# A change to a kernel

A Trainium2 kernel in Tile. Each change is traced through the code before it is run; then its result is given, and at the end why.

## The inputs

From the reference program:

~~~python
kernel_name = 'mk_flamingo_gated_d2_seqx_r4_0fbf85'
~~~

The reference program's inputs, by name, type and shape:

~~~text
x: float32 [4, 512, 256]
ctx_1024: float32 [4, 512, 256]
g_xattn: float32 [2]
g_ffn: float32 [2]
L0_xattn_Wq: float32 [256, 256]
L0_xattn_bq: float32 [256]
L0_xattn_Wk: float32 [256, 256]
L0_xattn_bk: float32 [256]
L0_xattn_Wv: float32 [256, 256]
L0_xattn_bv: float32 [256]
L0_xattn_Wo: float32 [256, 256]
L0_xattn_bo: float32 [256]
L0_ffn_W1: float32 [1024, 256]
L0_ffn_b1: float32 [1024]
L0_ffn_W2: float32 [256, 1024]
L0_ffn_b2: float32 [256]
L1_xattn_Wq: float32 [256, 256]
L1_xattn_Wk: float32 [256, 256]
L1_xattn_Wv: float32 [256, 256]
L1_ffn_W_router: float32 [256, 4]
L1_ffn_W1: float32 [4, 256, 1024]
L1_ffn_b1: float32 [4, 1024]
L1_ffn_Wo: float32 [1024, 256]
L1_ffn_bo: float32 [256]
L1_ffn_ln_gamma: float32 [256]
L1_ffn_ln_beta: float32 [256]
~~~

## The kernel

This version passes the check below. Parts that the changes do not touch are left out, as marked.

~~~python
from contextlib import ExitStack
import numpy as np
import concourse.bass as bass
import concourse.tile as tile
from concourse import mybir
from concourse.bass import ts
from concourse.masks import make_identity
from concourse._compat import with_exitstack
F32 = mybir.dt.float32
U32 = mybir.dt.uint32
AF = mybir.ActivationFunctionType
ALU = mybir.AluOpType
AX = mybir.AxisListType
PSUM = bass.MemoryType.PSUM
ET = mybir.EngineType
P = 128
B, S, D = 4, 512, 256
H, DK = 16, 16
NT = S // P
NC = D // P
HG = 4
HP = 32
VW = DK + 1
FF, NF = 1024, 8
NE = 4
SCALE = 1.0 / np.sqrt(DK)
DECAY = 0.1
TT = B * NT
T_FULL = 9
T_ALL = TT + NE - 1
LEAD = 6
SLOT = 3.1
SPARE = (DK, 0)
@with_exitstack
def flamingo_kernel(ctx: ExitStack, tc: tile.TileContext, t: dict, out: bass.AP):
# ... lines 36 to 39 left out
    const = ctx.enter_context(tc.tile_pool(name="const", bufs=1))
    wts = ctx.enter_context(tc.tile_pool(name="wts", bufs=2))
    dram = ctx.enter_context(tc.tile_pool(name="dram", bufs=1, space=bass.MemoryType.DRAM))
    sml = ctx.enter_context(tc.tile_pool(name="sml", bufs=4))
    ps = ctx.enter_context(tc.tile_pool(name="ps", bufs=8, space=PSUM))
    def bank_psum(name):
        return ps.tile([P, 512], F32, tag="bank", name=name)
    x = [const.tile([P, NT, D], F32, tag=f"x{b}", name=f"x{b}") for b in range(B)]
    cT = [const.tile([P, NC, S], F32, tag=f"cT{b}", name=f"cT{b}") for b in range(B)]
    def load_x(b):
        nc.sync.dma_start(out=x[b], in_=t["x"][b].rearrange("(n p) d -> p n d", p=P))
    def load_c(b, eng):
        eng.dma_start(out=cT[b], in_=t["ctxT"][b].rearrange("(c p) s -> p c s", p=P))
    def load_attn(layer):
        got = {}
        for src in ("wk", "wv", "wq"):
            w = const.tile([P, NC, D], F32, tag=src, name=f"{src}{layer}")
            nc.sync.dma_start(out=w, in_=t[f"{src}{layer}"].rearrange("(c p) f -> p c f", p=P))
            got[src] = w
        return got
    cols = const.tile([P, 3 * NC + 2 + 4 * NT], F32, tag="cols", name="cols")
# ... lines 61 to 68 left out
    gates = const.tile([P, 4], F32, tag="gates", name="gates")
# ... lines 70 to 72 left out
    rows = const.tile([P, 5, D], F32, tag="rows", name="rows")
    nc.sync.dma_start(out=rows, in_=t["rows"].partition_broadcast(P))
    bo0, b20, bo1, gam1, bet1 = (rows[:, i, :] for i in range(5))
    wo0 = const.tile([P, NC, D], F32, tag="wo0", name="wo0")
    nc.sync.dma_start(out=wo0, in_=t["wo0"].rearrange("(c p) f -> p c f", p=P))
    b10 = const.tile([P, NF], F32, tag="b10", name="b10")
    nc.sync.dma_start(out=b10, in_=t["b10"])
    def weight_place(name):
        return wts.tile([P, NC * FF + NF], F32, tag="wff", name=name)
# ... lines 82 to 89 left out
    wr = const.tile([P, NC, HP], F32, tag="wr", name="wr")
    nc.sync.dma_start(out=wr, in_=t["wr"].rearrange("(c p) e -> p c e", p=P))
    ident = const.tile([P, P], F32, tag="ident", name="ident")
    make_identity(nc, ident)
    power = const.tile([P, NT], F32, tag="power", name="power")
    nc.gpsimd.memset(power, -0.5)
    warm = const.tile([P, 1], F32, tag="warm", name="warm")
    nc.scalar.activation(warm, power[:, 0:1], AF.Exp)
    att = tc.tile_pool(name="att", bufs=2)
    act = att.__enter__()
    kpos = act.tile([P, S], F32, tag="q2", name="kpos")
# ... lines 101 to 103 left out
    bqk = const.tile([P, 2, NC, 2], F32, tag="bqk", name="bqk")
    kext = {}
    def query_key_biases():
        for i in range(2):
            for e in range(2):
                nc.vector.tensor_scalar_mul(bqk[:, i, :, e], qkb[:, i, :], half[:, e : e + 1])
    def key_rows(tt, e, eng):
        kx = wts.tile([P, S], F32, tag="xg", name=f"kx{tt}{e}", bufs=4)
        beta = sml.tile([P, NT], F32, tag="beta", name=f"beta{tt}{e}")
        eng.tensor_scalar(beta, ext[:, e, 1, :], bqk[:, 1, tt, e : e + 1], None, ALU.add)
        for kt in range(NT):
            eng.tensor_scalar(
                kx[:, ts(kt, P)], kpos[:, ts(kt, P)], ext[:, e, 0, kt : kt + 1],
                beta[:, kt : kt + 1], ALU.mult, ALU.add,
            )
        kext[tt, e] = kx
    tok = sml.tile([P, NT], F32, tag="tokpos", name="tokpos", bufs=1)
# ... lines 121 to 123 left out
    m_sb = [[], []]
    def maxima_places(layer):
        for e in range(2):
            m = act.tile([P, NT, HG, HP], F32, tag=f"m{layer}{e}", name=f"m{layer}{e}", bufs=1)
            nc.gpsimd.memset(m, 0.0)
            if layer == 0:
                for n in range(NT):
                    r = SPARE[e] + 1 + n
                    nc.gpsimd.memset(m[:, n, :, r : r + 1], -1.0)
                    nc.gpsimd.tensor_copy(
                        m[:, n, :, r + NT : r + NT + 1],
                        tok[:, n : n + 1].unsqueeze(1).to_broadcast([P, HG, 1]),
                    )
            m_sb[layer].append(m)
    def counting(shape, pattern, base, up, name):
        c = const.tile([P, *shape], F32, tag=name, name=name)
        nc.gpsimd.iota(
            c, pattern=pattern, base=base, channel_multiplier=up,
            allow_small_or_imprecise_dtypes=True,
        )
        return c
    dec = const.tile([P, P], F32, tag="dec", name="dec")
    tg = const.tile([P, 4], F32, tag="tg", name="tg")
    gx0, gx1, gf0, gf1 = (tg[:, i : i + 1] for i in range(4))
# ... lines 148 to 150 left out
    def decay():
        nc.scalar.activation(tg, gates, AF.Tanh)
        nc.scalar.activation(dec, dec, AF.Abs)
        nc.scalar.activation(dec, dec, AF.Exp, scale=-DECAY)
    VC = H * VW + HP - VW
    v_sb = []
    def value_places(i):
        v = act.tile([P, NT, VC + 1], F32, tag=f"v{i}", name=f"v{i}", bufs=1)
        nc.gpsimd.memset(v, 0.0)
        vh = v[:, :, 0 : H * VW].rearrange("p n (h w) -> p n h w", w=VW)
        for n in range(NT):
            nc.gpsimd.memset(vh[:, n, :, DK : DK + 1], 1.0)
        v_sb.append((v, vh))
    kone = const.tile([P, 2], F32, tag="kone", name="kone")
    ones = const.tile([P, P], F32, tag="ones", name="ones")
    before = const.tile([P, P], F32, tag="before", name="before")
    order = const.tile([P, NT, NE], F32, tag="order", name="order")
    made = {}
    count = const.tile([P, TT + 1, NE], F32, tag="count", name="count")
    def other_constants():
        nc.gpsimd.memset(kone, 1.0)
        nc.gpsimd.tensor_tensor(kone, kone, half, ALU.subtract)
        nc.gpsimd.memset(ones, 1.0)
        nc.gpsimd.memset(before, 1.0)
        nc.gpsimd.affine_select(
            before, before, pattern=[[1, P]], base=-1, channel_multiplier=-1,
            compare_op=ALU.is_ge, fill=0.0,
        )
        for e in range(NE):
            nc.gpsimd.memset(order[:, :, e : e + 1], float(NE - e))
        made["from_one"] = counting([P], [[1, P]], 1, 0, "from_one")
        made["tiles_of"] = counting([TT], [[P, TT]], 0, 0, "tiles_of")
        made["token"] = counting([TT], [[P, TT]], 1, 1, "token")
        made["part"] = counting([1], [[0, 1]], 0, 1, "part")
        made["below"] = const.tile([P, NE + 1, NE], F32, tag="below", name="below")
        nc.gpsimd.memset(made["below"], 0.0)
        for e in range(1, NE + 1):
            nc.gpsimd.memset(made["below"][:, e, 0:e], float(P))
        nc.gpsimd.memset(count[:, 0, :], 0.0)
        for row, g in ((b20, gf0), (gam1, gf1), (bet1, gf1)):
            nc.gpsimd.tensor_scalar(row, row, g, None, ALU.mult)
    def output_bias():
        bvm = wts.tile([P, 512], F32, tag="h", name="bvm", bufs=8)[:, 0 : NC * P]
        bvm = bvm.rearrange("p (c m) -> p c m", c=NC)
        nc.gpsimd.tensor_copy(bvm, bvc.unsqueeze(2).to_broadcast([P, NC, P]))
        pb = bank_psum("pbv")[:, 0:D]
        for c in range(NC):
            nc.tensor.matmul(
                pb, lhsT=bvm[:, c, :], rhs=wo0[:, c, :], start=(c == 0), stop=(c == NC - 1)
            )
        nc.vector.tensor_tensor(bo0, bo0, pb, ALU.add)
        nc.gpsimd.tensor_scalar(bo0, bo0, gx0, None, ALU.mult)
    def quantize(flat, name):
        thr = sml.tile([P, 2], F32, tag="qthr", name=f"qthr_{name}")
        part = sml.tile([P, 4], F32, tag="qpart", name=f"qpart_{name}")
        def totals():
            for i in range(4):
                dump = wts.tile([P, 512], F32, tag="h", name=f"abs_{name}{i}", bufs=8)
                nc.scalar.activation(dump, flat[:, ts(i, 512)], AF.Abs, accum_out=part[:, i : i + 1])
        def total():
            nc.vector.tensor_reduce(part[:, 0:1], part, AX.X, ALU.add)
        def limits():
            tot = bank_psum(f"qtot_{name}")
            nc.tensor.matmul(tot[:, 0:1], lhsT=ones, rhs=part[:, 0:1], start=True, stop=True)
            mean = sml.tile([P, 1], F32, tag="qmean", name=f"qmean_{name}")
            nc.vector.tensor_scalar(mean, tot[:, 0:1], 1.0 / (D * FF), 1e-5, ALU.mult, ALU.add)
            nc.vector.tensor_scalar(thr[:, 0:1], mean, 0.5, None, ALU.mult)
            nc.vector.tensor_scalar(thr[:, 1:2], mean, -0.5, None, ALU.mult)
        negs = {}
        def under(i):
            def run():
                negs[i] = wts.tile([P, 512], F32, tag="h", name=f"neg_{name}{i}", bufs=8)
                nc.gpsimd.tensor_scalar(negs[i], flat[:, ts(i, 512)], thr[:, 1:2], None, ALU.is_lt)
            return run
        def over(i):
            def run():
                w = flat[:, ts(i, 512)]
                nc.vector.scalar_tensor_tensor(w, w, thr[:, 0:1], negs[i], ALU.is_gt, ALU.subtract)
            return run
# ... lines 230 to 234 left out
    def layernorm(src, dst, eps, name, eng=None, sums=False, meanwhile=None):
        mv = sml.tile([P, NT, 2], F32, tag="mv", name=f"mv_{name}")
        var, rstd, fix, off = (
            sml.tile([P, NT], F32, tag=v, name=f"{v}_{name}") for v in ("var", "rstd", "fix", "off")
        )
        def half_stats(n0):
            for n in range(n0, n0 + NT // 2):
                st = sml.tile([P, 6], F32, tag="st", name=f"st_{name}{n}")
                nc.vector.bn_stats(st, src[:, n, :])
                nc.vector.bn_aggr(mv[:, n, :], st)
        def sum_stats():
            tot = sml.tile([P, 2, NT], F32, tag="tot", name=f"tot_{name}", bufs=1)
            dump = wts.tile([P, D], F32, tag="h", name=f"dump_{name}", bufs=8)
            for n in range(NT):
                nc.scalar.activation(dump, src[:, n, :], AF.Identity, accum_out=tot[:, 0, n : n + 1])
            nc.gpsimd.tensor_scalar(off, tot[:, 0, :], -1.0 / D, None, ALU.mult)
            for n in range(NT):
                nc.scalar.activation(
                    dump, src[:, n, :], AF.Square, bias=off[:, n : n + 1],
                    accum_out=tot[:, 1, n : n + 1],
                )
            nc.gpsimd.tensor_scalar(var, tot[:, 1, :], 1.0 / D, eps, ALU.mult, ALU.add)
        def deviations():
            if not sums:
                (nc.vector if meanwhile else nc.gpsimd).tensor_scalar(
                    var, mv[:, :, 1], eps, None, ALU.add
                )
            nc.gpsimd.tensor_tensor(rstd, var, power, ALU.pow)
            if meanwhile:
                meanwhile()
            g = nc.vector if meanwhile else nc.gpsimd
            g.tensor_tensor(fix, rstd, rstd, ALU.mult)
            g.tensor_tensor(fix, fix, var, ALU.mult)
            g.tensor_scalar(fix, fix, -0.5, 1.5, ALU.mult, ALU.add)
            g.tensor_tensor(rstd, rstd, fix, ALU.mult)
            if eng is None:
                if not sums:
                    nc.gpsimd.tensor_scalar(off, mv[:, :, 0], -1.0, None, ALU.mult)
                nc.gpsimd.tensor_tensor(off, off, rstd, ALU.mult)
        def first():
            if not sums:
                half_stats(0)
        def second():
            sum_stats() if sums else half_stats(NT // 2)
            deviations()
        def rows_(dst=dst):
            for n in range(NT):
                r = rstd[:, n : n + 1]
                if eng is None:
                    nc.scalar.activation(
                        dst[:, n, :], src[:, n, :], AF.Identity, bias=off[:, n : n + 1], scale=r
                    )
                else:
                    eng.tensor_scalar(
                        dst[:, n, :], src[:, n, :], mv[:, n, 0:1], r, ALU.subtract, ALU.mult
                    )
        return first, second, rows_
    def transposed(src, dst, name, alone=False):
        for c in range(NC):
            pt = bank_psum(f"pt_{name}{c}")
            for n in range(NT):
                nc.tensor.transpose(pt[:, ts(n, P)], src[:, n, ts(c, P)], ident)
            (nc.scalar.copy if alone or c == 0 else nc.vector.tensor_copy)(dst[:, c, :], pt)
    def residual(b, n0, operand, chunks, w, g, name):
        py = bank_psum(f"py_{name}{n0}").rearrange("p (j d) -> p j d", d=D)
        for n in range(2):
            for c in range(chunks):
                nc.tensor.matmul(
                    py[:, n, :], lhsT=operand(c, n0 + n), rhs=w[:, c, :],
                    start=(c == 0), stop=(c == chunks - 1),
                )
        xs = x[b][:, n0 : n0 + 2, :]
        nc.vector.scalar_tensor_tensor(xs, py, g, xs, ALU.mult, ALU.add)
    groups = [(layer, b, g // 2, g % 2) for layer in range(2) for b in range(B) for g in range(4)]
    xTs, qs, ks, q2s, pos, os_ = {}, {}, {}, {}, {}, {}
    ps_exp = {}
    def prepare(layer, b, eng=None, meanwhile=None):
        nm = f"a{layer}_{b}"
        st = {}
        def stats():
            st["xn"] = act.tile([P, NT, D], F32, tag="xn", name=f"xn_{nm}")
            first, st["more"], st["rows"] = layernorm(
                x[b], st["xn"], 1e-5, nm, eng, (layer, b) == (0, 1), meanwhile
            )
            first()
        def more_stats():
            st["more"]()
        def norm():
            st["rows"]()
        def turn():
            xTs[layer, b] = act.tile([P, NC, S], F32, tag="xT", name=f"xT_{nm}", bufs=3)
            transposed(st["xn"], xTs[layer, b], nm, layer == 0 and b > 0)
        def values(n0):
            def run():
                wv = attn_w[layer]["wv"]
                vh = v_sb[b % 2][1]
                pv = bank_psum(f"pv{nm}{n0}")
                for n in range(2):
                    for c in range(NC):
                        nc.tensor.matmul(
                            pv[:, ts(n, D)], lhsT=cT[b][:, c, ts(n0 + n, P)], rhs=wv[:, c, :],
                            start=(c == 0), stop=(c == NC - 1),
                        )
                if layer == 0:
                    nc.scalar.copy(
                        vh[:, n0 : n0 + 2, :, 0:DK], pv.rearrange("p (n h d) -> p n h d", n=2, d=DK)
                    )
                    return
                for n in range(2):
                    to = vh[:, n0 + n, :, 0:DK]
                    of = pv[:, ts(n, D)].rearrange("p (h d) -> p h d", d=DK)
                    if n == 0:
                        nc.scalar.activation(to, of, AF.Relu)
                    else:
                        nc.vector.tensor_scalar(to, of, 0.0, None, ALU.max)
            return run
        return (
            [(stats, 0, 0), (more_stats, 0, 1), (norm, 0, 1), (turn, 0.9, 1)],
            [(values(0), 1.75, 0), (values(2), 1.75, 0)],
        )
    def project(layer, b, tt):
        nm = f"{layer}_{b}{tt}"
        def product(w, src, name):
            pp = bank_psum(f"{name}{nm}")
            for c in range(NC):
                nc.tensor.matmul(
                    pp, lhsT=attn_w[layer][w][:, c, ts(tt, P)], rhs=src[:, c, :],
                    start=(c == 0), stop=(c == NC - 1),
                )
            return pp
        def key_half(pk, e):
            k = act.tile([P, S], F32, tag="k", name=f"k{nm}{e}", bufs=5)
            h = half[:, e : e + 1]
            if layer == 0:
                nc.vector.scalar_tensor_tensor(k, pk, h, kext[tt, e], ALU.mult, ALU.add)
            elif e == 0:
                nc.scalar.activation(k, pk, AF.Relu, bias=kone[:, e : e + 1], scale=h)
            else:
                nc.vector.tensor_scalar(k, pk, h, kone[:, e : e + 1], ALU.mult, ALU.max)
            ks[layer, b, tt, e] = k
        def keys(between=None):
            pk = product("wk", cT[b], "pk")
            if between:
                between()
                key_half(pk, 0)
                return lambda: key_half(pk, 1)
            for e in range(2):
                key_half(pk, e)
        def queries():
            pq = product("wq", xTs[layer, b], "pq")
            for e in range(2):
                q = act.tile([P, S], F32, tag="q", name=f"q{nm}{e}", bufs=4)
                h = half[:, e : e + 1]
                if layer == 0:
                    nc.scalar.activation(q, pq, AF.Identity, bias=bqk[:, 0, tt, e : e + 1], scale=h)
                elif e == 0:
                    nc.scalar.activation(q, pq, AF.Relu, scale=h)
                else:
                    nc.vector.tensor_scalar(q, pq, h, 0.0, ALU.mult, ALU.max)
                qs[layer, b, tt, e] = q
        return [(keys, 1.75, 1), (queries, 1.75, 0)]
    def score(out_, lhs, rhs, i, n):
        r = slice(i * HP, (i + 1) * HP)
        nc.tensor.matmul(out_, lhsT=lhs[r, ts(n, P)], rhs=rhs[r, :], start=True, stop=True)
    def maxima(v, pair):
        g = groups[v // NT]
        n = v % NT
        pm = [bank_psum(f"pm{v}{pair}{i}") for i in range(2)]
        for i in range(2):
            score(pm[i], qs[g], ks[g], 2 * pair + i, n)
        m = m_sb[g[0]][g[3]]
        r = SPARE[g[3]]
        def drain():
            for i in range(2):
                nc.vector.tensor_reduce(m[:, n, 2 * pair + i, r : r + 1], pm[i], AX.X, ALU.max)
        return drain
    def weights(u, pair):
        g = groups[u // NT]
        kt = u % NT
        psc = [bank_psum(f"psc{u}{pair}{i}") for i in range(2)]
        for i in range(2):
            score(psc[i], ks[g], q2s[g], 2 * pair + i, kt)
        def drain():
            p = act.tile([P, 2, S], F32, tag="p", name=f"p{u}{pair}", bufs=10)
            for i in range(2):
                nc.scalar.activation(p[:, i, :], psc[i], AF.Exp, scale=SCALE)
            if g[0] == 0:
                d = p[:, :, ts(kt, P)]
                nc.gpsimd.tensor_tensor(d, d, dec.unsqueeze(1).to_broadcast([P, 2, P]), ALU.mult)
            ps_exp[u, pair] = p
        return drain
    def scores(u, vs):
        ms = [(maxima, v, pair) for v in vs for pair in range(2)]
        ws = [(weights, u, 1 - pair) for pair in range(2)] if 0 <= u < n_units else []
        while ms or ws:
            if ms and ws:
                quad = [ms.pop(0), ws.pop(0)]
            else:
                left = ms or ws
                quad = [left.pop(0), left.pop(0)]
            for drain in [f(w, pair) for f, w, pair in quad]:
                drain()
    def weighted(s):
        layer, b, tt, e = groups[s]
        po = bank_psum(f"po{s}")
        for kt in range(NT):
            for i in range(HG):
                c0 = (8 * tt + 2 * i + e) * VW
                nc.tensor.matmul(
                    po[i * HP : (i + 1) * HP, :], lhsT=v_sb[b % 2][0][:, kt, c0 : c0 + HP],
                    rhs=ps_exp[NT * s + kt, i // 2][:, i % 2, :],
                    start=(kt == 0), stop=(kt == NT - 1),
                )
        pos[s] = act.tile([P, S], F32, tag="oT", name=f"oT{s}")
        nc.scalar.copy(pos[s], po)
    def turned(shifted, divided):
        if shifted is not None:
            g = groups[shifted]
            m = m_sb[g[0]][g[3]]
            pm = bank_psum(f"pmT{shifted}")
            for n in range(NT):
                nc.tensor.transpose(pm[:, ts(n, P)], m[:, n].rearrange("p h w -> p (h w)"), ident)
            q2s[g] = act.tile([P, S], F32, tag="q2", name=f"q2_{shifted}")
            nc.vector.tensor_tensor(q2s[g], qs[g], pm, ALU.subtract)
        if divided is not None:
            layer, b, tt, e = groups[divided]
            pn = bank_psum(f"pn{divided}")
            for n in range(NT):
                nc.tensor.transpose(pn[:, ts(n, P)], pos[divided][:, ts(n, P)], ident)
            pn = pn.rearrange("p (n h w) -> p n h w", h=HG, w=HP)
            rec = sml.tile([P, NT, HG], F32, tag="rec", name=f"rec{divided}")
            nc.vector.reciprocal(rec, pn[:, :, :, DK])
            if layer == 1:
                nc.vector.tensor_scalar_mul(rec, rec, gx1)
            if (tt, e) == (0, 0):
                os_[layer, b] = act.tile([P, NT, D], F32, tag="o", name=f"o{layer}_{b}")
            ov = os_[layer, b].rearrange("p n (t i e d) -> p n t i e d", t=NC, i=HG, e=2)
            nc.vector.tensor_tensor(
                ov[:, :, tt, :, e, :], pn[:, :, :, 0:DK],
                rec.unsqueeze(3).to_broadcast([P, NT, HG, DK]), ALU.mult,
            )
            if layer == 1:
                eng = nc.vector if b >= B - 2 and (tt, e) == (1, 1) else nc.gpsimd
                xv = x[b].rearrange("p n (t i e d) -> p n t i e d", t=NC, i=HG, e=2)[:, :, tt, :, e, :]
                eng.tensor_tensor(xv, xv, ov[:, :, tt, :, e, :], ALU.add)
    def ffn0(b):
        st = {}
        def turn_o():
            st["oT"] = act.tile([P, NC, S], F32, tag="xT", name=f"oTT{b}", bufs=3)
            nc.gpsimd.tensor_tensor(
                x[b], x[b], bo0.unsqueeze(1).to_broadcast([P, NT, D]), ALU.add
            )
            transposed(os_[0, b], st["oT"], f"o{b}", True)
        def product(n0):
            return lambda: residual(
                b, n0, lambda c, n: st["oT"][:, c, ts(n, P)], NC, wo0, gx0, f"wo{b}"
            )
        def stats():
            first, st["more"], st["rows"] = layernorm(x[b], None, 1e-5, f"f0_{b}")
            first()
        def more_stats():
            st["more"]()
        def norm():
            st["xn"] = act.tile([P, NT, D], F32, tag="xn", name=f"xn_f0_{b}")
            st["rows"](st["xn"])
            nc.gpsimd.tensor_tensor(
                x[b], x[b], b20.unsqueeze(1).to_broadcast([P, NT, D]), ALU.add
            )
        def turn():
            st["xT"] = act.tile([P, NC, S], F32, tag="xT", name=f"xTf0_{b}", bufs=3)
            transposed(st["xn"], st["xT"], f"f0_{b}")
        def hidden(f):
            def run():
                ph = bank_psum(f"ph{b}{f}")
                for c in range(NC):
                    nc.tensor.matmul(
                        ph, lhsT=w1q[:, c, ts(f, P)], rhs=st["xT"][:, c, :],
                        start=(c == 0), stop=(c == NC - 1),
                    )
                h = st["h", f] = wts.tile([P, S], F32, tag="h", name=f"h{b}{f}", bufs=8)
                if f % 2 == 0:
                    nc.scalar.activation(h, ph, AF.Relu, bias=b10[:, f : f + 1])
                else:
                    nc.vector.tensor_scalar(h, ph, b10[:, f : f + 1], 0.0, ALU.add, ALU.max)
            return run
        def output(n2):
            return lambda: residual(
                b, n2, lambda c, n: st["h", c][:, ts(n, P)], NF, w2q, gf0, f"f0{b}"
            )
        return (
            [
                (turn_o, 0.9, 0), (product(0), 1.75, 1), (product(2), 1.75, 0), (stats, 0, 1),
                (more_stats, 0, 1),
            ],
            [
                (norm, 0, 0), (turn, 0.9, 1), *((hidden(f), 1.75, int(f == 0)) for f in range(NF)),
                (output(0), 3.45, 1), (output(2), 3.45, 0),
            ],
        )
    rows_d = dram.tile([B * S, 2 * D], F32, tag="rows_d", name="rows_d")
    onehot = const.tile([P, TT, NE], F32, tag="onehot", name="onehot")
    rank = const.tile([P, TT, NE], F32, tag="rank", name="rank")
    taken = const.tile([P, NE], F32, tag="taken", name="taken")
    get = const.tile([P, T_ALL], U32, tag="get", name="get")
    put = const.tile([P, T_ALL], U32, tag="put", name="put")
    wrow = const.tile([P, T_ALL], U32, tag="wrow", name="wrow")
    def route(b, eng=None):
        st = {}
        def stats():
            st["xn"] = act.tile([P, NT, D], F32, tag="xn", name=f"xn_f1_{b}")
            first, st["more"], st["rows"] = layernorm(
                x[b], st["xn"], 1e-5, f"f1_{b}", eng
            )
            first()
        def more_stats():
            st["more"]()
        def norm():
            st["rows"]()
            (eng or nc.gpsimd).tensor_tensor(
                x[b], x[b], bet1.unsqueeze(1).to_broadcast([P, NT, D]), ALU.add
            )
            rd = rows_d[b * S : (b + 1) * S, :].rearrange("(n p) d -> p n d", p=P)
            nc.sync.dma_start(out=rd[:, :, 0:D], in_=st["xn"])
            nc.sync.dma_start(out=rd[:, :, D : 2 * D], in_=x[b])
        def turn():
            st["xT"] = act.tile([P, NC, S], F32, tag="xT", name=f"xTf1_{b}", bufs=3)
            transposed(st["xn"], st["xT"], f"f1_{b}")
        def products():
            plT = bank_psum(f"plT{b}")[:, 0:P]
            for c in range(NC):
                for n in range(NT):
                    nc.tensor.matmul(
                        plT[n * HP : (n + 1) * HP, :], lhsT=wr[:, c, :], rhs=st["xT"][:, c, ts(n, P)],
                        start=(c == 0), stop=(c == NC - 1),
                    )
            st["lT"] = const.tile([P, P], F32, tag="dec", name=f"lT{b}")
            nc.scalar.copy(st["lT"], plT)
        def logits():
            plg = bank_psum(f"plg{b}")[:, 0:P]
            nc.tensor.transpose(plg, st["lT"], ident)
            plg = plg.rearrange("p (n e) -> p n e", e=HP)[:, :, 0:NE]
            top = sml.tile([P, NT], F32, tag="top", name=f"top{b}")
            nc.vector.tensor_reduce(top, plg, AX.X, ALU.max)
            oh = onehot[:, ts(b, NT), :]
            nc.vector.tensor_tensor(oh, plg, top.unsqueeze(2).to_broadcast([P, NT, NE]), ALU.is_ge)
            nc.vector.tensor_tensor(oh, oh, order, ALU.mult)
            nc.vector.tensor_reduce(top, oh, AX.X, ALU.max)
            nc.vector.tensor_tensor(oh, oh, top.unsqueeze(2).to_broadcast([P, NT, NE]), ALU.is_equal)
        def ranks():
            prk = bank_psum(f"prk{b}")[:, 0 : 2 * NT * NE].rearrange(
                "p (i n e) -> p i n e", i=2, e=NE
            )
            oh = onehot[:, ts(b, NT), :]
            for i, m in enumerate((before, ones)):
                nc.tensor.matmul(prk[:, i], lhsT=m, rhs=oh, start=True, stop=True)
            for n in range(NT):
                k = b * NT + n
                nc.vector.tensor_tensor(count[:, k + 1, :], count[:, k, :], prk[:, 1, n, :], ALU.add)
            nc.vector.tensor_tensor(
                rank[:, ts(b, NT), :], prk[:, 0], count[:, b * NT : (b + 1) * NT, :], ALU.add
            )
        return [
            (stats, 0, 0), (more_stats, 0, 1), (norm, 0, 1), (turn, 0.9, 1), (products, 0.6, 1),
            (logits, 0.2, 1), (ranks, 0.5, 1),
        ]
    def dispatch(second):
        tiles = (TT, T_ALL - T_FULL) if second else ((B - 1) * NT, T_FULL)
        K, T = tiles
        j0 = T_FULL if second else 0
        nm = f"d{int(second)}"
        st = {}
        def small(shape, tag):
            return sml.tile([P, *shape], F32, tag=f"d_{tag}", name=f"{tag}_{nm}", bufs=1)
        def across(v, *shape):
            return v.to_broadcast([P, *shape])
        def lists():
            left = small([NE], "left")
            if second:
                nc.vector.tensor_tensor(left, count[:, K, :], taken, ALU.subtract)
            else:
                nc.vector.tensor_scalar(left, count[:, K, :], float(1 - P), None, ALU.add)
            more = small([NE, TT], "more")
            nc.vector.tensor_tensor(
                more, across(left.unsqueeze(2), NE, TT), across(made["tiles_of"].unsqueeze(1), NE, TT), ALU.is_gt
            )
            n_of = small([NE], "n_of")
            nc.vector.tensor_reduce(n_of, more, AX.X, ALU.add)
            part = small([NE + 1, NE], "part")
            nc.vector.tensor_tensor(part, made["below"], across(n_of.unsqueeze(1), NE + 1, NE), ALU.mult)
            ends = small([NE + 1], "ends")
            nc.vector.tensor_reduce(ends, part, AX.X, ALU.add)
            first = ends[:, 0:NE]
            if second:
                first = small([NE], "first")
                nc.vector.tensor_tensor(first, ends[:, 0:NE], taken, ALU.subtract)
            else:
                nc.vector.tensor_scalar(ends, ends, float(P * T), None, ALU.min)
                nc.vector.tensor_tensor(taken, ends[:, 1 : NE + 1], ends[:, 0:NE], ALU.subtract)
            st.update(ends=ends, first=first)
        def token_places():
            ends, first = st["ends"], st["first"]
            at = small([TT, NE], "at")[:, 0:K, :]
            nc.vector.tensor_tensor(at, rank[:, 0:K, :], across(first.unsqueeze(1), K, NE), ALU.add)
# ... lines 638 to 665 left out
        def by_expert():
            ends = st["ends"]
            past = small([T_ALL - T_FULL, NE - 1], "past")[:, 0:T, :]
            nc.vector.tensor_tensor(
                past, across(made["tiles_of"][:, 0:T].unsqueeze(2), T, NE - 1),
                across(ends[:, 1:NE].unsqueeze(1), T, NE - 1), ALU.is_ge,
            )
            ex = small([T_ALL - T_FULL], "ex")[:, 0:T]
            nc.vector.tensor_reduce(ex, past, AX.X, ALU.add)
            nc.vector.tensor_scalar(
                wrow[:, j0 : j0 + T], ex, float(P), made["part"][:, 0:1], ALU.mult, ALU.add
            )
        def picked(k0):
            def run():
                pool, tag, bufs = (act, "oT", 2) if second else (wts, "xg", 4)
                sel = pool.tile([P, 4, P], F32, tag=tag, name=f"sel_{nm}{k0}", bufs=bufs)
                nc.vector.tensor_tensor(
                    sel, across(made["from_one"].unsqueeze(1), 4, P),
                    across(st["row1"][:, k0 : k0 + 4].unsqueeze(2), 4, P), ALU.is_equal,
                )
                st["sel", k0] = sel
            return run
        def gathered(k0):
            def run():
                pid = bank_psum(f"pid_{nm}{k0}")[:, 0:T]
                for k in range(4):
                    nc.tensor.matmul(
                        pid, lhsT=st["sel", k0][:, k, :], rhs=st["tid"][:, k0 + k, :],
                        start=(k == 0), stop=(k == 3),
                    )
                if k0 == 0:
                    st["pid"] = small([T_ALL - T_FULL], "pid")[:, 0:T]
                    nc.vector.tensor_copy(st["pid"], pid)
                else:
                    nc.vector.tensor_tensor(st["pid"], st["pid"], pid, ALU.add)
                if k0 + 4 == K:
                    nc.vector.tensor_scalar(
                        get[:, j0 : j0 + T], st["pid"], 1.0, -1.0, ALU.max, ALU.add
                    )
                    none = small([T_ALL - T_FULL], "none")[:, 0:T]
                    nc.vector.tensor_scalar(
                        none, st["pid"], 0.0, float(2 * B * S), ALU.is_equal, ALU.mult
                    )
                    nc.vector.scalar_tensor_tensor(
                        put[:, j0 : j0 + T], st["pid"], -1.0, none, ALU.add, ALU.add
                    )
# ... lines 712 to 719 left out
    def fetch_rows(j):
        have = (B if j >= T_FULL else B - 1) * S
        xg[j] = wts.tile([P, 2 * D], F32, tag="xg", name=f"xg{j}", bufs=4)
        nc.gpsimd.indirect_dma_start(
            out=xg[j], out_offset=None, in_=rows_d[0:have, :],
            in_offset=bass.IndirectOffsetOnAxis(ap=get[:, j : j + 1], axis=0),
            bounds_check=have - 1, oob_is_err=False,
        )
    def fetch_weights(j):
        if j % 5 < 2:
            wg[j] = weight_place(f"wg{j}")
        else:
            wg[j] = act.tile([P, NC * FF + NF], F32, tag="wg", name=f"wg{j}", bufs=3)
        nc.gpsimd.indirect_dma_start(
            out=wg[j], out_offset=None, in_=t["w1e"],
            in_offset=bass.IndirectOffsetOnAxis(ap=wrow[:, j : j + 1], axis=0),
            bounds_check=NE * P - 1, oob_is_err=False,
        )
    n_units = len(groups) * NT
    chains = []
    def chain(steps, start, end, *after):
        last = [end] * len(steps)
        for i in range(len(steps) - 2, -1, -1):
            last[i] = last[i + 1] - max(steps[i + 1][2], 1 if steps[i][1] and steps[i + 1][1] else 0)
        c = dict(steps=list(zip(steps, last)), ready=start, after=after, done=None)
        chains.append(c)
        return c
    def first_unit(layer, b):
        return 4 * NT * (B * layer + b)
    ffn = head = None
    ffns = []
    for b in range(B):
        first, rest = ffn0(b)
        end = first_unit(1, b) - 15
        head = chain(first, 4 * NT * (b + 1) + 3, 4 * NT * (b + 1) + 9, head)
        ffn = chain(rest, 0, end, head, ffn)
        ffns.append(ffn)
    for layer in range(2):
        for b in range(B):
            u0 = first_unit(layer, b)
            lead, values = prepare(layer, b)
            if (layer, b) == (0, 1):
                early_none, early, early_rows, turn_1 = (job for job, *_ in lead)
                turned_1 = chain([*values, (turn_1, 0.9, 4)], -NT + 1, 4)
                chain(project(layer, b, 0), 5, u0 - LEAD - 2, turned_1)
            elif u0:
                chain(
                    [*lead, *project(layer, b, 0)], u0 - 14, u0 - LEAD - 2,
                    ffns[b] if layer else None,
                )
                chain(values, u0 - 8, u0 + 2)
            chain(project(layer, b, 1), max(u0 - 4, 0), u0)
    (totals1, *_), *quant1 = quantize(w1f, "w1")
    (totals2, *_), *quant2 = quantize(w2f, "w2")
    quant = chain(quant1, 4, 17)
    chain(quant2, 12, 29, quant)
    chain([(output_bias, 0.9, 0)], 6, 14)
    fetches = [
        (lambda j=j, f=f: f(j), 0, 0)
        for f, j in (
            (fetch_rows, 0), (fetch_weights, 0), (fetch_rows, 1), (fetch_weights, 1), (fetch_rows, 2),
# ... lines 781 to 783 left out
    for b in range(B - 1):
        u0 = first_unit(1, b + 1)
        if b < B - 2:
            chain(route(b), u0 + 4, u0 + 13)
        else:
            heads, *rest = dispatch(False)
            heads[0] = (heads[0][0], 0, 0)
            chain([*route(b), *heads, *sum(rest, []), *fetches], u0 + 2, n_units - 5)
    def slot(u):
        used = 0.0
        if u >= NT and u % NT == 0:
            weighted(u // NT - 1)
            used += 3.5
        if u % NT == 2 and u > 0:
            s = u // NT
            turned(s + 1 if s + 1 < len(groups) else None, s - 1 if s > 0 else None)
            used += 1.0
        while True:
            can = []
            for c in chains:
                if not c["steps"] or c["ready"] > u:
                    continue
                if any(a and (a["steps"] or a["done"] >= u) for a in c["after"]):
                    continue
                (job, cost, _), last = c["steps"][0]
                if last <= u or cost == 0 or used + cost / 2 < SLOT:
                    can.append((last, len(can), c))
            if not can:
                return
            c = min(can, key=lambda i: i[:2])[2]
            (job, cost, _), last = c["steps"].pop(0)
            job()
            used += cost
            c["done"] = u
            if c["steps"]:
                c["ready"] = u + c["steps"][0][0][2]
    xs, hs, ys = {}, {}, {}
    def turn_tile(j):
        pt = bank_psum(f"ptx{j}")[:, 0 : NC * P]
        for c in range(NC):
            nc.tensor.transpose(pt[:, ts(c, P)], xg[j][:, ts(c, P)], ident)
        xs[j] = wts.tile([P, NC, P], F32, tag="xs", name=f"xs{j}", bufs=2)
        copy = nc.vector.tensor_copy if j < 2 else nc.scalar.copy
        copy(xs[j], pt.rearrange("p (c n) -> p c n", c=NC))
    maxima_places(0)
    value_places(0)
    query_key_biases()
    lead, values = prepare(0, 0, nc.vector, lambda: key_rows(0, 0, nc.vector))
    keys, queries = project(0, 0, 0)
    for job, *_ in lead[:3]:
# ... lines 834 to 839 left out
    queries[0]()
    chain(values, -NT, -NT + 1)
    for u in range(-NT, n_units):
        if u == -NT + 1:
            key_rows(0, 1, nc.vector)
            other_half()
            early_none()
            early()
        if u == -NT + 2:
            totals1()
            early_rows()
            totals2()
        if u == 0:
            turned(0, None)
            other_constants()
        if u == 4:
            maxima_places(1)
        if u == first_unit(0, B - 1) + 1:
            attn_w.append(load_attn(1))
        if u == first_unit(1, 2) + 2:
            wo1 = [const.tile([P, NF // 2, D], F32, tag=f"cT{i}", name=f"wo1{i}") for i in range(2)]
            for i, w in enumerate(wo1):
                rw = t["wo1"][i * FF // 2 : (i + 1) * FF // 2, :]
                nc.sync.dma_start(out=w, in_=rw.rearrange("(c p) f -> p c f", p=P))
        if u == n_units - 1:
            turn_tile(0)
        vs = [u + NT] if u < 0 else [2 * u + NT, 2 * u + NT + 1] if u < LEAD - NT else [u + LEAD]
        scores(u, [v for v in vs if v < n_units])
        slot(u)
    assert not any(c["steps"] for c in chains), [c for c in chains if c["steps"]]
    def hidden_tile(j):
        w = wg[j][:, 0 : NC * FF].rearrange("p (c f) -> p c f", c=NC)
        for f2 in range(2):
            ha = wts.tile([P, NF // 2, P], F32, tag="h", name=f"ha{j}{f2}", bufs=8)
            hs[j, f2] = ha
            ph = bank_psum(f"pg{j}{f2}").rearrange("p (f n) -> p f n", n=P)
            for f in range(NF // 2):
                for c in range(NC):
                    nc.tensor.matmul(
                        ph[:, f, :], lhsT=w[:, c, ts(f2 * NF // 2 + f, P)], rhs=xs[j][:, c, :],
                        start=(c == 0), stop=(c == NC - 1),
                    )
            for f in range(NF // 2):
                fa = f2 * NF // 2 + f
                nc.scalar.activation(
                    ha[:, f, :], ph[:, f, :], AF.Gelu,
                    bias=wg[j][:, NC * FF + fa : NC * FF + fa + 1],
                )
    def output_tile(j):
        y = ys[j] = wts.tile([P, S], F32, tag="h", name=f"y{j}", bufs=8)[:, 0:D]
        nc.vector.tensor_tensor(y, xg[j][:, 0:D], bo1, ALU.add)
        py = bank_psum(f"pyf1_{j}")[:, 0:D]
        for f in range(NF):
            nc.tensor.matmul(
                py, lhsT=hs[j, f // 4][:, f % 4, :], rhs=wo1[f // 4][:, f % 4, :],
                start=(f == 0), stop=(f == NF - 1),
            )
        nc.vector.tensor_tensor(y, y, py, ALU.add)
    def norm_tile(j):
        y = ys[j]
        st = sml.tile([P, 6], F32, tag="st", name=f"st_y{j}")
        nc.vector.bn_stats(st, y)
        mv = sml.tile([P, NT, 2], F32, tag="mv", name=f"mv_y{j}")
        nc.vector.bn_aggr(mv[:, 0, :], st)
        var, rstd, fix = (sml.tile([P, NT], F32, tag=v, name=f"{v}_y{j}") for v in ("var", "rstd", "fix"))
        nc.vector.tensor_scalar(var[:, 0:1], mv[:, 0, 1:2], 1e-12, None, ALU.add)
        nc.gpsimd.tensor_tensor(rstd[:, 0:1], var[:, 0:1], power[:, 0:1], ALU.pow)
        nc.vector.scalar_tensor_tensor(y, y, mv[:, 0, 0:1], gam1, ALU.subtract, ALU.mult)
        nc.vector.scalar_tensor_tensor(
            fix[:, 0:1], rstd[:, 0:1], var[:, 0:1], rstd[:, 0:1], ALU.mult, ALU.mult
# ... lines 910 to 913 left out
            y, y, rstd[:, 0:1], xg[j][:, D : 2 * D], ALU.mult, ALU.add
        )
    def put_tile(j):
        nc.gpsimd.indirect_dma_start(
            out=out.rearrange("b s d -> (b s) d"),
            out_offset=bass.IndirectOffsetOnAxis(ap=put[:, j : j + 1], axis=0),
            in_=ys.pop(j), in_offset=None, bounds_check=B * S - 1, oob_is_err=False,
        )
    last = len(groups) - 1
    hidden_tile(0)
    weighted(last)
    turn_tile(1)
    turned(None, last)
    att.__exit__(None, None, None)
    act = ctx.enter_context(tc.tile_pool(name="moe", bufs=2))
    fetch_weights(2)
    fetch_weights(3)
    stats3, more3, norm3, turn3, products3, logits3, ranks3 = (job for job, *_ in route(B - 1, nc.vector))
    (lists, token_places, by_tile), sels, (by_expert,), sums = (
        [job for job, *_ in part] for part in dispatch(True)
    )
    stats3()
    more3()
    norm3()
    early = {
# ... lines 939 to 942 left out
    for j in range(1, T_ALL + 2):
# ... lines 944 to 956 left out
        if j + 3 < T_ALL:
            assert j + 3 < T_FULL or not (early or late)
            fetch_rows(j + 3)
            fetch_weights(j + 3)
def _extra_rows():
    o = np.zeros((HG, HP, 2, 2, NT), np.float32)
    for e in range(2):
        o[:, SPARE[e], e, 1, :] = 1.0
        for n in range(NT):
            for kt in range(NT):
                o[:, SPARE[e] + 1 + n, e, 0, kt] = DECAY / SCALE * np.sign(n - kt)
                o[:, SPARE[e] + 1 + NT + n, e, 1, kt] = -DECAY / SCALE * np.sign(n - kt)
    return o.reshape(P, 2, 2, NT)
def _halves():
    o = np.zeros((HG, 2, DK, 2), np.float32)
    for e in range(2):
        o[:, e, :, e] = 1.0
    return o.reshape(P, 2)
def kernel(**inputs):
# ... lines 976 to 978 left out
    a = {
# ... lines 980 to 983 left out
        "wv0": i["L0_xattn_Wv"].T,
        "wo0": i["L0_xattn_Wo"].T,
        "wq1": i["L1_xattn_Wq"].T,
        "wk1": i["L1_xattn_Wk"].T,
# ... lines 988 to 1017 left out
    for name, v in a.items():
        arrays[f"in_{name}_dram"] = np.ascontiguousarray(v)
        aps[name] = nc.dram_tensor(f"in_{name}_dram", v.shape, F32, kind="ExternalInput").ap()
    out = nc.dram_tensor("out_dram", (B, S, D), F32, kind="ExternalOutput").ap()
# ... lines 1022 to 1026 left out
~~~

## The check

Each version is built for the chip and then run in the instruction-level simulator with its race detector on. The run must end, and the outputs must be finite and agree with the reference within bounds. A version can fail by a data race, a semaphore race, a deadlock, NaN or inf, wrong values, a read of memory that it has not written, or a refusal by the build. The simulator fills memory that was never written with NaN and refuses most reads of bytes that still belong to an earlier tile. Tile gives a tile its slot at its first write; tiles of one tag take their slots in the order in which the code first writes them, while other ready work may be reordered; a deadlock over slots is found when the kernel is built.

## Change 1, to the kernel above

~~~diff
--- before.py
+++ after.py
@@ -322,7 +322,7 @@
         def norm():
             st["rows"]()
         def turn():
-            xTs[layer, b] = act.tile([P, NC, S], F32, tag="xT", name=f"xT_{nm}", bufs=3)
+            xTs[layer, b] = act.tile([P, NC, S], F32, tag="xT", name=f"xT_{nm}", bufs=2)
             transposed(st["xn"], xTs[layer, b], nm, layer == 0 and b > 0)
         def values(n0):
             def run():
@@ -447,47 +447,60 @@
                 )
         pos[s] = act.tile([P, S], F32, tag="oT", name=f"oT{s}")
         nc.scalar.copy(pos[s], po)
-    def turned(shifted, divided):
-        if shifted is not None:
-            g = groups[shifted]
-            m = m_sb[g[0]][g[3]]
-            pm = bank_psum(f"pmT{shifted}")
-            for n in range(NT):
-                nc.tensor.transpose(pm[:, ts(n, P)], m[:, n].rearrange("p h w -> p (h w)"), ident)
-            q2s[g] = act.tile([P, S], F32, tag="q2", name=f"q2_{shifted}")
-            nc.vector.tensor_tensor(q2s[g], qs[g], pm, ALU.subtract)
-        if divided is not None:
-            layer, b, tt, e = groups[divided]
-            pn = bank_psum(f"pn{divided}")
-            for n in range(NT):
-                nc.tensor.transpose(pn[:, ts(n, P)], pos[divided][:, ts(n, P)], ident)
-            pn = pn.rearrange("p (n h w) -> p n h w", h=HG, w=HP)
-            rec = sml.tile([P, NT, HG], F32, tag="rec", name=f"rec{divided}")
-            nc.vector.reciprocal(rec, pn[:, :, :, DK])
-            if layer == 1:
-                nc.vector.tensor_scalar_mul(rec, rec, gx1)
-            if (tt, e) == (0, 0):
-                os_[layer, b] = act.tile([P, NT, D], F32, tag="o", name=f"o{layer}_{b}")
-            ov = os_[layer, b].rearrange("p n (t i e d) -> p n t i e d", t=NC, i=HG, e=2)
-            nc.vector.tensor_tensor(
-                ov[:, :, tt, :, e, :], pn[:, :, :, 0:DK],
-                rec.unsqueeze(3).to_broadcast([P, NT, HG, DK]), ALU.mult,
-            )
-            if layer == 1:
-                eng = nc.vector if b >= B - 2 and (tt, e) == (1, 1) else nc.gpsimd
-                xv = x[b].rearrange("p n (t i e d) -> p n t i e d", t=NC, i=HG, e=2)[:, :, tt, :, e, :]
-                eng.tensor_tensor(xv, xv, ov[:, :, tt, :, e, :], ALU.add)
+    def shifted(s):
+        g = groups[s]
+        m = m_sb[g[0]][g[3]]
+        pm = bank_psum(f"pmT{s}")
+        for n in range(NT):
+            nc.tensor.transpose(pm[:, ts(n, P)], m[:, n].rearrange("p h w -> p (h w)"), ident)
+        q2s[g] = act.tile([P, S], F32, tag="q2", name=f"q2_{s}")
+        nc.vector.tensor_tensor(q2s[g], qs[g], pm, ALU.subtract)
+    TB = S // HP
+    def divided_blocks(s):
+        layer, b, tt, e = groups[s]
+        if e == 0:
+            blocks[b, tt] = act.tile([P, 2, TB, HP], F32, tag="blocks", name=f"blocks{s}", bufs=1)
+        turn, both = (blocks[b, tt][:, i] for i in range(2))
+        nc.vector.transpose(turn.rearrange("p a w -> p (a w)"), pos[s])
+        rec = sml.tile([P, TB], F32, tag="rec", name=f"rec{s}")
+        nc.vector.reciprocal(rec, turn[:, :, DK])
+        if (tt, e) == (0, 0):
+            os_[layer, b] = act.tile([P, NC, S], F32, tag="o", name=f"o{layer}_{b}")
+        nc.vector.tensor_tensor(
+            both[:, :, e * DK : (e + 1) * DK], turn[:, :, 0:DK],
+            rec.unsqueeze(2).to_broadcast([P, TB, DK]), ALU.mult,
+        )
+        if e == 1:
+            nc.vector.transpose(os_[layer, b][:, tt, :], both.rearrange("p a w -> p (a w)"))
+    blocks = {}
+    def divided(s):
+        layer, b, tt, e = groups[s]
+        pn = bank_psum(f"pn{s}")
+        for n in range(NT):
+            nc.tensor.transpose(pn[:, ts(n, P)], pos[s][:, ts(n, P)], ident)
+        pn = pn.rearrange("p (n h w) -> p n h w", h=HG, w=HP)
+        rec = sml.tile([P, NT, HG], F32, tag="rec", name=f"rec{s}")
+        nc.vector.reciprocal(rec, pn[:, :, :, DK])
+        nc.vector.tensor_scalar_mul(rec, rec, gx1)
+        if (tt, e) == (0, 0):
+            os_[layer, b] = act.tile([P, NT, D], F32, tag="o", name=f"o{layer}_{b}")
+        ov = os_[layer, b].rearrange("p n (t i e d) -> p n t i e d", t=NC, i=HG, e=2)
+        ov = ov[:, :, tt, :, e, :]
+        nc.vector.tensor_tensor(
+            ov, pn[:, :, :, 0:DK], rec.unsqueeze(3).to_broadcast([P, NT, HG, DK]), ALU.mult
+        )
+        eng = nc.vector if b >= B - 2 and (tt, e) == (1, 1) else nc.gpsimd
+        xv = x[b].rearrange("p n (t i e d) -> p n t i e d", t=NC, i=HG, e=2)[:, :, tt, :, e, :]
+        eng.tensor_tensor(xv, xv, ov, ALU.add)
     def ffn0(b):
         st = {}
-        def turn_o():
-            st["oT"] = act.tile([P, NC, S], F32, tag="xT", name=f"oTT{b}", bufs=3)
+        def output_biases():
             nc.gpsimd.tensor_tensor(
                 x[b], x[b], bo0.unsqueeze(1).to_broadcast([P, NT, D]), ALU.add
             )
-            transposed(os_[0, b], st["oT"], f"o{b}", True)
         def product(n0):
             return lambda: residual(
-                b, n0, lambda c, n: st["oT"][:, c, ts(n, P)], NC, wo0, gx0, f"wo{b}"
+                b, n0, lambda c, n: os_[0, b][:, c, ts(n, P)], NC, wo0, gx0, f"wo{b}"
             )
         def stats():
             first, st["more"], st["rows"] = layernorm(x[b], None, 1e-5, f"f0_{b}")
@@ -501,7 +514,7 @@
                 x[b], x[b], b20.unsqueeze(1).to_broadcast([P, NT, D]), ALU.add
             )
         def turn():
-            st["xT"] = act.tile([P, NC, S], F32, tag="xT", name=f"xTf0_{b}", bufs=3)
+            st["xT"] = act.tile([P, NC, S], F32, tag="xT", name=f"xTf0_{b}", bufs=2)
             transposed(st["xn"], st["xT"], f"f0_{b}")
         def hidden(f):
             def run():
@@ -523,7 +536,7 @@
             )
         return (
             [
-                (turn_o, 0.9, 0), (product(0), 1.75, 1), (product(2), 1.75, 0), (stats, 0, 1),
+                (output_biases, 0, 0), (product(0), 1.75, 2), (product(2), 1.75, 0), (stats, 0, 1),
                 (more_stats, 0, 1),
             ],
             [
@@ -557,7 +570,7 @@
             nc.sync.dma_start(out=rd[:, :, 0:D], in_=st["xn"])
             nc.sync.dma_start(out=rd[:, :, D : 2 * D], in_=x[b])
         def turn():
-            st["xT"] = act.tile([P, NC, S], F32, tag="xT", name=f"xTf1_{b}", bufs=3)
+            st["xT"] = act.tile([P, NC, S], F32, tag="blocks", name=f"xTf1_{b}", bufs=1)
             transposed(st["xn"], st["xT"], f"f1_{b}")
         def products():
             plT = bank_psum(f"plT{b}")[:, 0:P]
@@ -751,7 +764,7 @@
     for b in range(B):
         first, rest = ffn0(b)
         end = first_unit(1, b) - 15
-        head = chain(first, 4 * NT * (b + 1) + 3, 4 * NT * (b + 1) + 9, head)
+        head = chain(first, 4 * NT * (b + 1), 4 * NT * (b + 1) + 8, head)
         ffn = chain(rest, 0, end, head, ffn)
         ffns.append(ffn)
     for layer in range(2):
@@ -796,8 +809,14 @@
             used += 3.5
         if u % NT == 2 and u > 0:
             s = u // NT
-            turned(s + 1 if s + 1 < len(groups) else None, s - 1 if s > 0 else None)
-            used += 1.0
+            if s + 1 < len(groups):
+                shifted(s + 1)
+                used += 0.5
+            if s > 0 and groups[s - 1][0] == 1:
+                divided(s - 1)
+                used += 0.5
+        if u % NT == 1 and u > NT and groups[u // NT - 1][0] == 0:
+            divided_blocks(u // NT - 1)
         while True:
             can = []
             for c in chains:
@@ -850,7 +869,7 @@
             early_rows()
             totals2()
         if u == 0:
-            turned(0, None)
+            shifted(0)
             other_constants()
         if u == 4:
             maxima_places(1)
@@ -923,7 +942,7 @@
     hidden_tile(0)
     weighted(last)
     turn_tile(1)
-    turned(None, last)
+    divided(last)
     att.__exit__(None, None, None)
     act = ctx.enter_context(tc.tile_pool(name="moe", bufs=2))
     fetch_weights(2)
~~~

### Trace

1. The diff, in order.
 - `prepare.turn`: tag `xT` goes from `bufs=3` to 2.
 - `turned` splits into `shifted` (tag `q2`, one bank), `divided_blocks` (new tag `blocks`, `bufs=1`, `[P, 2, TB, HP]`; `rec`; `os_` as `[P, NC, S]`; two `nc.vector.transpose`) and `divided` (the old PSUM path).
 - `ffn0`: `turn_o` becomes `output_biases`. `product` reads `os_[0, b]`, and its gap is 2.
 - `ffn0.turn`: `xT` at `bufs=2`. `route.turn`: tag `blocks`, `bufs=1`.
 - Head chains start at `4 * NT * (b + 1)` and end 8 later.
 - `slot`: `shifted` and `divided` at `u % 4 == 2`, `divided_blocks` at `u % 4 == 1`. The call at u=0 and the tail call are renamed.

2. Does the vector path give the right layout? `TB` is 512/32 = 16. `pos[s]` is `[128, 512]`; row 32i+w holds component w of head 8tt+2i+e, with w=16 the sum of the weights. The Trainium skill states that the Vector engine's transpose works on independent 32×32 blocks, from SBUF to SBUF. Hence `turn[32i+q, a, w] = pos[32i+w, 32a+q]`: partitions carry tokens within a block, and `turn[:, :, DK]` is the sum for that token and head. The multiplication puts the 16 values at `e * DK`. The second transpose gives `os_[32i+16e+d, tt, 32a+q]`. Row 32i+16e+d of chunk tt is feature 128tt+32i+16e+d, which is 16(8tt+2i+e)+d. This is the order of `wo0` under `"(c p) f -> p c f"`, and columns are tokens. So `os_[0, b][:, c, ts(n, P)]` is the lhsT that the removed transposes through PSUM produced.

3. Is any byte read before its write? `po` has four 32-row matmul outputs covering 128 rows, and `nc.scalar.copy(pos[s], po)` covers all of `pos[s]`. `turn` is written whole by its transpose. `both` gets columns 0:16 at e=0 and 16:32 at e=1, and is transposed only under `if e == 1`, after the second write. `os_` chunk tt is written whole. Each `[:, i]` half is contiguous, so the flattened operands are `[128, 512]`, like `pos[s]`. No operand is in PSUM and all start at partition 0, so the two SBUF inputs of the multiply share a quadrant. Nothing unwritten is read.

4. Is `blocks[b, tt]` there at e=1? Groups run (tt,e) = (0,0), (0,1), (1,0), (1,1) within b. First trips: u=5 gives s=0, creating `blocks[0,0]`; u=9 gives s=1, reusing it. u=13 gives s=2, a new tile in the single slot, whose predecessor's last reader was issued at u=9 and needs nothing from it. Last: u=65 gives s=15, still layer 0. At u=69 s=16 is layer 1 and the guard stops it. `weighted(s)` is issued at u=4(s+1), one unit earlier, so `pos[s]` exists. `blocks = {}` is executed before any call.

5. Is every group divided exactly once? At u=66, s-1=15 is layer 0 and skipped. At u=70 group 16 goes to `divided`. The loop ends at u=127; u=126 takes group 30, and `divided(last)` takes 31. The removed `if layer == 1` guards are then always true. `shifted(s + 1)` runs at the same units as before.

6. Can a product be issued before `os_` is complete? For b the last transpose is s=4b+3 at u=16b+17. The head is ready at 16b+16, where `output_biases` has cost 0. After it `c["ready"] = u + 2`, at least 16b+18. The line `if not c["steps"] or c["ready"] > u: continue` holds even a forced step back. Within u=16b+17 the block call also precedes the chain loop. The writer is therefore issued first, and Tile adds the RAW edge. The gap of 2 closes this.

7. Does the earlier `output_biases` meet an unfinished `bo0`? `output_bias` has ready 6 and end 14, so it is forced by u=14; the first head step is at u=16. Its GpSimd scaling by `gx0` is issued before the add, and both are tracked. The add touches `x[0]` after layer 0's statistics in the prologue. For later b, the lead of `prepare(0, b)` ends by 16b-8.

8. Do two `xT` slots suffice? Attention tiles: `xTs[0,0]` is last read about u=0, because project tt=1 is forced there; `xTs[0,1]` lives from at most 4 to 16; b=2 from about 21 to 32; b=3 from about 37 to 48. Layer 1: about 53 to 64, 69 to 80, 85 to 96, 101 to 112. From b=2 of layer 0 on, each lead starts at u0-14, two units after the previous tile's last deadline. FFN tiles are one at a time: `ffn` is chained after the previous `ffn`, and all hidden reads precede its outputs. At most two live; the former third and fourth users, `oTT` and `xTf1`, have left the tag. No cycle over slots.

9. Does `route` collide with the other user of `blocks`? The first route chain starts at u=84, past u=65. Routes start at 84, 100 and 114, and each tile is read only by `products`, right after `turn`. The first two end by 93 and 109. The fourth is after `att.__exit__`, in the new pool. Both shapes are 4096 bytes per partition.

10. Space: `xT` loses 4096 bytes and `blocks` adds 4096; `o` and `rec` keep their bytes (4096 and 64). The later pool goes from three slots to one. No growth.

11. Does starting the FFN earlier pass unfinished weights? For b=0 the head runs biases 16, products 18, stats 19, more 20; norm comes about 21, turn 22, hidden from 23. `quant` is bounded by 17, before hidden. `quant2` is bounded by 29; eight hiddens at 1.75 each compete with `values` (two, about u=25) and project (about u=29), and `weighted` blocks u=24, 28, 32. That puts hidden 7 near 33 and the output after it. The lines 230 to 234 that list the quantize steps are left out, but the deadlines on the printed chains hold. The `neg` tiles in tag `h` free themselves through `over`, which needs no hidden tile.

12. Tag `o` at two slots: `o0_b` is first written at u=16b+9 and read by the products by about 16b+22; `o0_{b+2}` comes 32 units after. `o1_0` at u=70 needs `o0_2`, finished about u=54. No wait can cycle.

13. Weighing: no fault was found. The riskiest new access is the product's read of `os_[0, b]`, written by the Vector block transpose; it is closed by `(product(0), 1.75, 2)` with the ready rule and by the index count of step 2. The remaining doubt is the builder's acceptance of a float32 Vector transpose, on which the Trainium skill does not give a dtype limit. The forecast is that the version passes.

Verdict before the run: it passes the check (chance of passing: 87 in 100).

### Result

The version passed the check. It also gave the right result on a Trainium2 chip.

## Why change 1 passed

A near version deadlocked:

~~~text
DeadlockException: Deadlock detected!
Tile xTf1_0_4584 (needed by I-4590, InstTensorCopy from kernel.py::297) is waiting for a slot of tag 'xT' of pool 'att' (bufs=2); all of that tag's slots are held by xT_a1_2_4461, xTf0_3_4170.
Tile psc8800_4614 (needed by I-4616, InstMatmult from kernel.py::398) is waiting for a slot of tag 'bank' of pool 'ps' (bufs=8); all of that tag's slots are held by pm9400_4597, pm9401_4598, pm9410_4610, pm9411_4611, psc8810_4601, psc8811_4602, pt_f1_00_4585, pt_f1_01_4591.
If the tiles on a line above must be live at the same time, raise bufs= for their tag or give some of them another tag.
  line 1042, in kernel: with tile.TileContext(nc) as tc:
~~~

From that version to this one:

~~~diff
--- before.py
+++ after.py
@@ -459,5 +459,7 @@
     def divided_blocks(s):
         layer, b, tt, e = groups[s]
-        turn = act.tile([P, TB, HP], F32, tag="turn", name=f"turn{s}", bufs=1)
+        if e == 0:
+            blocks[b, tt] = act.tile([P, 2, TB, HP], F32, tag="blocks", name=f"blocks{s}", bufs=1)
+        turn, both = (blocks[b, tt][:, i] for i in range(2))
         nc.vector.transpose(turn.rearrange("p a w -> p (a w)"), pos[s])
         rec = sml.tile([P, TB], F32, tag="rec", name=f"rec{s}")
@@ -465,7 +467,4 @@
         if (tt, e) == (0, 0):
             os_[layer, b] = act.tile([P, NC, S], F32, tag="o", name=f"o{layer}_{b}")
-        if e == 0:
-            blocks[b, tt] = act.tile([P, TB, HP], F32, tag="both", name=f"both{b}{tt}", bufs=1)
-        both = blocks[b, tt]
         nc.vector.tensor_tensor(
             both[:, :, e * DK : (e + 1) * DK], turn[:, :, 0:DK],
@@ -572,5 +571,5 @@
             nc.sync.dma_start(out=rd[:, :, D : 2 * D], in_=x[b])
         def turn():
-            st["xT"] = act.tile([P, NC, S], F32, tag="xT", name=f"xTf1_{b}", bufs=2)
+            st["xT"] = act.tile([P, NC, S], F32, tag="blocks", name=f"xTf1_{b}", bufs=1)
             transposed(st["xn"], st["xT"], f"f1_{b}")
         def products():
~~~

The likeliest place to break was tag `xT`, cut to `bufs=2`. From u=85 to 96 the tile `xT_a1_2` can be live, since project tt=1 is forced only at u=96. The last FFN chain ends at `first_unit(1, b) - 15`, which is 97 for b=3, so `xTf0_3` can be live in the same units. The first route chain starts at u=84, putting its `turn` at u=87 at the earliest. In the near version that turn asked for a third `xT` slot. The message names it: `xTf1_0` waits while `xT_a1_2` and `xTf0_3` hold both slots. Its copy could not run, so `pt_f1_00` and `pt_f1_01` kept two of the eight banks, the others were held by `pm94` and `psc881` tiles, and `psc8800` waited. The later matmuls that would free the `xT` tiles were likely issued behind it.

Here `tag="blocks", name=f"xTf1_{b}", bufs=1` takes the tile out of `xT`. The `blocks` slot is idle by then: `divided_blocks` last runs at u=65, and each tile is 4096 bytes per partition. The kernel before the change had `bufs=3`. The deciding rule comes from the message: tiles that must be live together need their own slots. The vector transpose layout also holds; the Trainium skill gives 32×32 blocks.

The trace in hindsight. Steps 8 and 9 decided it: attention and FFN tiles fill two `xT` slots, and the route tile uses `blocks` only after u=65.

Step 12 holds: the `tile()` call for `o0_b` comes with s=4b at u=16b+5, but its first write is the transpose under `if e == 1`, with s=4b+1 at u=16b+9.

Step 11 counts the head of b=0 one unit early. At u=18 `shifted` and `product(0)` bring `used` to at least 2.25, and 2.25 + 0.875 is not below `SLOT`, while the deadline of `product(2)` is 22. So `product(2)` comes at 19 at the earliest, the statistics at 20 and the hidden steps from 24, which is later and does no harm.

The float32 vector transpose left open in step 13 is settled by the build and by the chip run. Step 11's timing of hidden 7 is an estimate, and the length of the quantize chains rests on left-out lines; the pass bears out the order.

To carry over. When a change lowers `bufs` on a tag shared by several chains, list for each user the earliest write and the latest forced read, and count how many overlap at the busiest unit. A tile moved to another tag needs that tag's last earlier reader checked too.
